# A change to a kernel

A Trainium2 kernel in raw Bass. Each change is traced through the code before it is run; then its result is given, and at the end why.

## The inputs

The reference program's inputs, by name, type and shape:

~~~text
x: float32 [32, 128, 128]
ctx_1024: float32 [32, 128, 128]
L0_xattn_Wq: float32 [128, 128]
L0_xattn_bq: float32 [128]
L0_xattn_Wk: float32 [128, 128]
L0_xattn_bk: float32 [128]
L0_xattn_Wv: float32 [128, 128]
L0_xattn_bv: float32 [128]
L0_xattn_Wo: float32 [128, 128]
L0_xattn_bo: float32 [128]
L0_ffn_conf_w: float32 [8, 128]
L0_ffn_conf_b: float32 [8]
L0_ffn_gate_w: float32 [8, 512, 128]
L0_ffn_up_w: float32 [8, 512, 128]
L0_ffn_down_w: float32 [8, 128, 512]
L0_ffn_wealth: float32 [8]
~~~

## The kernel

This version passes the check below. Parts that the changes do not touch are left out, as marked.

~~~python
from contextlib import ExitStack
import concourse.bass as bass
from concourse import mybir
ALU = mybir.AluOpType
ACT = mybir.ActivationFunctionType
AX_X = mybir.AxisListType.X
F32 = mybir.dt.float32
F16 = mybir.dt.float16
BF16 = mybir.dt.bfloat16
U32 = mybir.dt.uint32
I32 = mybir.dt.int32
P = 128
WSCALE = 64.0
EPS = 1e-5
def attention_moe_kernel(nc, x_tok, ctx_t, qk_pack, vo_pack, w_pack, out_tok):
    L, NB, D = x_tok.shape
    E, _, I3 = w_pack.shape
    I = I3 // 3
    H, HD = 16, D // 16
    UB = 4
    UNITS = NB // UB
    UT = UB * L
    CH = 64
    NCH = UB * L // CH
    RG = 4
    RJ = 2 * RG
    SPAN = L + CH
    IC = I // P
    HC = IC // 2
    TOP = 2
    NT = NB * L
    TB = 2
    TT = TB * P
    REGION = NT + TT
    ROW = D + 2
    BLOCKS = (NT * TOP + E * (P - 1)) // P
    SINGLES = E + 1
    PAIRS = -(-(BLOCKS - SINGLES) // TB)
    TILES = PAIRS + SINGLES
    FULL_UNITS = UNITS - 2
    FULL = (FULL_UNITS * UT * TOP - E * (TT - 1)) // TT
    LATER = TILES - FULL
    LATER_PAIRS = PAIRS - FULL
    SEGS = 2 * E
    FAR = 4.0 * NT
    assert L == P and D == P and E == UNITS and HD == 8 and L == 2 * CH
    with ExitStack() as ctx:
        def sb(name, shape, dt=F32):
            return ctx.enter_context(nc.sbuf_tensor(name, shape, dt))
        def sem(name):
            return ctx.enter_context(nc.semaphore(name))
        ident = sb("ident", [P, P])
        causal = sb("causal", [P, CH])
        headmask = sb("headmask", [P, 4])
        headsel = sb("headsel", [P, RG, 4])
        ones = sb("ones", [P, P])
        minus_half = sb("minus_half", [P, UB])
        zero = sb("zero", [P, UB])
        eps = sb("eps", [P, UB])
        carrier = sb("carrier", [P, 5])
        iota8 = sb("iota8", [P, E])
        qk_s = sb("qk_s", [P, 2 * P + 2])
        Wk_s, Wq_s, bk_c, bq_c = qk_s[:, 0:P], qk_s[:, P:2 * P], qk_s[:, 2 * P:2 * P + 1], qk_s[:, 2 * P + 1:2 * P + 2]
        vo_s = sb("vo_s", [P, 4 * P + 3 * E])
        Wv_s, Wo_s, bv_b, bo_b = (vo_s[:, k * P:(k + 1) * P] for k in range(4))
        confT, cb_b, wealth_b = (vo_s[:, 4 * P + k * E:4 * P + (k + 1) * E] for k in range(3))
        bq_neg, bk_neg = sb("bq_neg", [P, 1]), sb("bk_neg", [P, 1])
# ... lines 68 to 83 left out
        Z = sb("Z", [P, UT])
# ... lines 85 to 99 left out
        vdiff = sb("vdiff", [P, UB])
        vexp = sb("vexp", [P, UB])
        wts = sb("wts", [P, UB])
# ... lines 103 to 105 left out
        before = sb("before", [P, E], BF16)
# ... lines 107 to 115 left out
        token_rows = [sb(f"token_rows{i}", [P, UB, TOP, ROW]) for i in range(2)]
# ... lines 117 to 148 left out
        W = 3 * IC * P
        w_hi = sb("w_hi", [P, E * W], F16)
        w_lo = sb("w_lo", [P, E * W], F16)
        METAS = 8
# ... lines 153 to 161 left out
        def halves_of(held, n):
            dims = " ".join("abcd"[:len(held.shape) - 1])
            flat = held[:].rearrange(f"p {dims} -> p ({dims})").bitcast(F16)
            return [flat[:, j * 2 * W1:(j + 1) * 2 * W1] for j in range(n)]
# ... lines 166 to 171 left out
        BACK = UNITS // 2 * UB * TOP * P
        y_back = [w[:, 0:2 * BACK].bitcast(F32).rearrange("p (u b s d) -> p u b s d", u=UNITS // 2, b=UB, s=TOP)
                  for w in (w_hi, w_lo)]
        by_expert = nc.dram_tensor("by_expert", (E * REGION + TT, ROW), F32, kind="Internal").ap()
        by_expert_halves = by_expert.bitcast(F16)
        by_token = nc.dram_tensor("by_token", (NT * TOP, D), F32, kind="Internal").ap()
        low_banks = [ctx.enter_context(nc.psum_tensor(f"bank{i}", [P, 512], F32)) for i in range(2)]
        scores4 = ctx.enter_context(nc.psum_tensor("scores4", [P, RG, 512], F32))
        high_banks = [ctx.enter_context(nc.psum_tensor(f"bank{i}", [P, 512], F32)) for i in range(6, 8)]
# ... lines 181 to 224 left out
        row_id_done = sem("row_id_done")
        id_next = sem("id_next")
        lg_ps = sem("lg_ps")
        lg_done = sem("lg_done")
        lg_exp = sem("lg_exp")
        router = sem("router")
        top_done = sem("top_done")
        vdiff_done = sem("vdiff_done")
        vexp_act = sem("vexp_act")
        weights_done = sem("weights_done")
        rank_ps = sem("rank_ps")
        placing = sem("placing")
        before_done = sem("before_done")
        rows_to_done = sem("rows_to_done")
        dispatched = [sem(f"dispatched{i}") for i in range(2)]
        padded = sem("padded")
        count_ps = sem("count_ps")
        pad_at_done = sem("pad_at_done")
        full_ps = sem("full_ps")
# ... lines 244 to 258 left out
        y_stored = [sem(f"y_stored{i}") for i in range(4)]
        y_loaded = [sem(f"y_loaded{i}") for i in range(UNITS)]
        sum_done = sem("sum_done")
        out_done = sem("out_done")
        stored = sem("stored")
        block = ctx.enter_context(nc.Block())
        FULL_TABLE = 11
        TABLE = 22
        ROWS_AT = 19
        N_EARLY = 10
        N_MADE = 30
        def units(engine, body):
            for u in range(UNITS):
                body(u, u % 2)
        def tiles(engine, step, ahead=0):
            for i in range(TILES + ahead):
                step(i, i % 4)
        def size(i):
            return 1 if isinstance(i, int) and i >= PAIRS else TB
        def blocks(i):
            return TB * i if not isinstance(i, int) else TB * min(i, PAIRS) + max(0, i - PAIRS)
        def half_slot(i, q):
            return q if size(i) == TB else blocks(i) % 2
        def stored_before(i):
            return 16 * TB * (i // 4) if not isinstance(i, int) else 16 * sum(size(j) for j in range(i % 4, i, 4))
        def meta_free(i):
            return 16 * sum(size(j) for j in range(i % 4, i - METAS + 1, 4))
        def at_least(i, n):
            return not isinstance(i, int) or i >= n
        def before_end(i, n=TILES):
            return not isinstance(i, int) or i < n
        def tail_bank(u):
            return bank[4] if last(u) else bank[7]
        def first(u):
            return isinstance(u, int) and u == 0
        def last(u):
            return isinstance(u, int) and u == UNITS - 1
        @block.sync
        def _(sp):
            def load_unit(u, par):
                if not (isinstance(u, int) and u < 2):
                    sp.wait_ge(x_loaded[par], 16 * ((u - par) // 2) if isinstance(u, int) else 16 * (u // 2))
                sp.dma_start(x_all[:, bass.ds(u * UB, UB), :], x_tok[:, bass.ds(u * UB, UB), :]).then_inc(x_loaded[par], 16)
                if not (isinstance(u, int) and u < 2):
                    sp.wait_ge(v_ps, 2 * (u - 1))
                    sp.wait_ge(k_ps, u - 1)
                sp.dma_start(cT[par][:], ctx_t[:, bass.ds(u * NCH, NCH), :]).then_inc(ctx_loaded[par], 16)
            def load_w(u, par):
                if not (isinstance(u, int) and u < 2):
                    sp.wait_ge(wlo_done, 3 * (u - 1))
                sp.dma_start(w_raw[par][:], w_pack[bass.ds(u, 1), :, :].rearrange("o p (m i) -> p (o m) i", m=3)).then_inc(w_loaded[par], 16)
# ... lines 310 to 315 left out
            for u in range(2, UNITS):
                load_unit(u, u % 2)
                load_w(u, u % 2)
            sp.wait_ge(const_made, N_MADE)
            pad_rows = pad_row[:].unsqueeze(1).to_broadcast([P, TB, ROW])
            sp.dma_start(by_expert[E * REGION:E * REGION + TT, :].rearrange("(s p) r -> p s r", s=TB), pad_rows).then_inc(padded, 16)
            def pad():
                sp.wait_ge(pad_at_done, 1)
                for e in range(E):
                    at = sp.value_load(pad_at[0:1, e:e + 1], min_val=e * REGION, max_val=e * REGION + NT)
                    sp.dma_start(by_expert[bass.ds(at, TT), :].rearrange("(s p) r -> p s r", s=TB), pad_rows).then_inc(padded, 16)
# ... lines 327 to 345 left out
            SINGLE_AT = FULL + 1
            def load_single(j):
                if j == 0:
                    sp.wait_ge(table, TABLE)
                    sp.wait_ge(av_done, UB * UNITS)
                col = sp.value_load(cols_at[0:1, 1 + PAIRS + j:2 + PAIRS + j], min_val=0, max_val=(E - 1) * 3 * I)
                held = single_w[j]
                sp.dma_start(held[:, 0:W1], w_hi[:, bass.ds(col, W1)]).then_inc(single_loaded[j], 16)
                sp.dma_start(held[:, W1:2 * W1], w_lo[:, bass.ds(col, W1)]).then_inc(single_loaded[j], 16)
            def load_step(i, k):
                load_tile(i, k)
                for j in range(SINGLES):
                    if i == SINGLE_AT + 3 * j // 2:
                        load_single(j)
# ... lines 360 to 370 left out
        def _(pool):
            n_made = [0]
            def made(ins):
                ins.then_inc(const_made, 1)
                n_made[0] += 1
                pool.wait_ge(const_made, n_made[0])
            def rstd(mv_done, mv, ve, nm, ve_done, rs, rs_done, shift, shift_done, u):
                pool.wait_ge(mv_done, UB * (u + 1))
                pool.tensor_tensor(nm[:], zero[:], mv[:, :, 0], ALU.subtract).then_inc(ve_done, 1)
                pool.tensor_tensor(ve[:], mv[:, :, 1], eps[:], ALU.add).then_inc(ve_done, 1)
                pool.wait_ge(ve_done, 2 * u + 2)
                pool.tensor_tensor(rs[:], ve[:], minus_half[:], ALU.pow).then_inc(rs_done, 1)
                pool.wait_ge(rs_done, u + 1)
                pool.tensor_tensor(shift[:], nm[:], rs[:], ALU.mult).then_inc(shift_done, 1)
            def front(u):
                rstd(mv1_done, mv1, ve1, nm1, ve1_done, rstd1, rstd1_done, shift1, shift1_done, u)
            def tail(u):
                rstd(mv2_done, mv2, ve2, nm2, ve2_done, rstd2, rstd2_done, shift2, shift2_done, u)
            def tail_rows(u, par):
                pool.wait_ge(row_hi_done, u + 1)
                for s in range(TOP):
                    pool.tensor_tensor(row_halves[par][:, :, s, D:2 * D], x2hat[par][:], row_halves[par][:, :, s, 0:D], ALU.subtract).then_inc(row_lo_done, 1)
                if not first(u):
                    pool.wait_ge(id_next, u)
                pool.tensor_tensor(row_ids[par][:, :, :, D + 1], pair_id[:], unit_start[:], ALU.add).then_inc(row_id_done, 1)
            def dispatch(u, batches):
                if 0 in batches:
                    pool.wait_ge(row_lo_done, TOP * (u + 1))
                    pool.wait_ge(weights_done, TOP * (u + 1))
                    pool.wait_ge(rows_to_done, u + 1)
                    pool.wait_ge(row_id_done, u + 1)
                    pool.tensor_tensor(unit_start[:], unit_start[:], unit_ids[:], ALU.add).then_inc(id_next, 1)
                for b in batches:
                    for s in range(TOP):
                        pool.indirect_dma_start(by_expert, bass.IndirectOffsetOnAxis(ap=rows_to[u % 2][:, s, b:b + 1], axis=0),
                                                token_rows[u % 2][:, b, s, :], None).then_inc(dispatched[u % 2], 16)
            def body(u, par):
                if not last(u):
                    front(u + 1)
                else:
                    dispatch(u - 2, range(UB - 1))
                if not first(u):
                    tail(u - 1)
                if u >= 2 and not last(u):
                    dispatch(u - 2, range(UB - 1))
                if u >= 2:
                    dispatch(u - 2, range(UB - 1, UB))
                if not first(u):
                    tail_rows(u - 1, 1 - par)
            made(pool.memset(ones[:], 1.0))
            made(pool.affine_select(ident[:], ones[:], [[1, P]], ALU.is_equal, 0.0, base=0, channel_multiplier=-1))
            made(pool.memset(minus_half[:], -0.5))
            made(pool.memset(eps[:], EPS))
            made(pool.memset(zero[:], 0.0))
            front(0)
            made(pool.memset(causal[:], 1.0))
            for half in range(2):
                rows = slice(half * CH, half * CH + CH)
                made(pool.affine_select(causal[rows, :], causal[rows, :], [[1, CH]], ALU.is_ge, 0.0, base=0, channel_multiplier=-1))
            ones_h = ones[:, 0:H].rearrange("p (r j) -> p r j", r=RG)
            made(pool.affine_select(headsel[:], ones_h, [[-4 * HD, RG], [-HD, 4]], ALU.is_ge, 0.0, base=0, channel_multiplier=1))
            made(pool.affine_select(headsel[:], headsel[:], [[4 * HD, RG], [HD, 4]], ALU.is_ge, 0.0, base=HD - 1, channel_multiplier=-1))
            made(pool.iota(iota8[:], [[1, E]], base=0, channel_multiplier=0, allow_small_or_imprecise_dtypes=True))
            made(pool.memset(ones_b[:], 1.0))
            made(pool.affine_select(earlier[:], ones_b[:], [[1, P]], ALU.is_gt, 0.0, base=0, channel_multiplier=-1))
            made(pool.iota(region[:], [[REGION, E]], base=0, channel_multiplier=0, allow_small_or_imprecise_dtypes=True))
            made(pool.iota(pair_id[:], [[TOP * L, UB], [1, TOP]], base=0, channel_multiplier=TOP))
            made(pool.iota(full_no[:], [[TB, FULL]], base=0, channel_multiplier=0, allow_small_or_imprecise_dtypes=True))
            made(pool.memset(taken_to[:], 0.0))
# ... lines 440 to 450 left out
            made(pool.memset(pad_row[:, D + 1:D + 2], FAR))
            made(pool.tensor_copy(pad_row[:, D + 1:D + 2].bitcast(U32), pad_row[:, D + 1:D + 2]))
            units(pool, body)
            dispatch(UNITS - 2, range(UB - 1))
            tail(UNITS - 1)
            dispatch(UNITS - 2, range(UB - 1, UB))
            def tile_step(i, k):
                pool.wait_ge(y_done, blocks(i + 1))
                for s in range(size(i)):
                    pool.indirect_dma_start(by_token, bass.IndirectOffsetOnAxis(ap=row_number[:, i % METAS, s, 1:2], axis=0),
                                            y_sb[:, k, s, :], None, bounds_check=NT * TOP - 1,
                                            oob_is_err=False).then_inc(y_stored[k], 16)
                if i == 3:
                    tail_rows(UNITS - 1, (UNITS - 1) % 2)
                if 5 <= i < 5 + UB:
                    dispatch(UNITS - 1, [i - 5])
            tiles(pool, tile_step)
        @block.scalar
        def _(act):
            def weights(u, par, m):
                act.wait_ge(w_loaded[par], 16 * (u // 2) + 16)
                act.activation(w_hi[:, bass.ds(u * (3 * I) + m * I, I)], w_raw[par][:, m, :], ACT.Copy, scale=WSCALE).then_inc(whi_done, 1)
            def norm(dst, u, rs, shift, done):
                for b in range(UB):
                    act.activation(dst[:, b, :], x_all[:, bass.ds(u * UB + b, 1), :].rearrange("p o d -> p (o d)"),
                                   ACT.Identity, bias=shift[:, b:b + 1], scale=rs[:, b:b + 1]).then_inc(done, 1)
            def front_norm(u):
                act.wait_ge(shift1_done, u + 1)
                if not first(u):
                    act.wait_ge(xT_ps, u)
                norm(xhat, u, rstd1, shift1, xhat_done)
            def tail_norm(u, par):
                act.wait_ge(shift2_done, u + 1)
                if u >= 2:
                    act.wait_ge(row_lo_done, TOP * (u - 1))
                norm(x2hat[par], u, rstd2, shift2, x2hat_done)
            def front_copy_x(u):
                act.wait_ge(xT_ps, u + 1)
                act.activation(xT[:], bank[0][:], ACT.Copy).then_inc(xT_copied, 1)
            def front_exp(u, m):
                ps, ready, bneg = ((bank[1], k_ps, bk_neg), (bank[0], q_ps, bq_neg))[m]
                act.wait_ge(ready, u + 1)
                act.activation(expn[:, m, :], ps[:], ACT.Relu, bias=bneg[:], scale=-1.0).then_inc(neg_done, 1)
                act.wait_ge(neg_done, 2 * u + m + 1)
                act.activation(expn[:, m, :], expn[:, m, :], ACT.Exp, scale=-1.0).then_inc(exp_done, 1)
            def front_keys(u, par, js):
                act.wait_ge(qk_done, 2 * u + 1)
                if not (isinstance(u, int) and u < 2):
                    act.wait_ge(scores_ps, UB * (u - 1))
                for j in js:
                    act.activation(Kexp[par][:, :, j, :], kT[:].rearrange("p (c s) -> p c s", s=CH), ACT.Copy,
                                   scale=headmask[:, j:j + 1]).then_inc(kexp_done, 1)
            def off_scores(u, b):
                act.wait_ge(scores_ps, UB * u + b + 1)
                if b >= 2 or not first(u):
                    act.wait_ge(av_done, UB * u + b - 1)
                act.activation(Pm[:, b % 2, :, CH:L].rearrange("p (r j) t -> p r j t", r=RG),
                               score_groups[:, :, :, CH:L], ACT.Copy).then_inc(off_done, 1)
            def tail_x2(u, par):
                act.wait_ge(x2T_ps, u + 1)
                act.activation(x2T[:], tail_bank(u), ACT.Copy).then_inc(x2T_copied, 1)
            def tail_rows(u, par):
                act.wait_ge(x2hat_done, UB * (u + 1))
                if u >= 2:
                    act.wait_ge(dispatched[par], 16 * UB * TOP * (u // 2))
                act.activation(row_halves[par][:, :, :, 0:D], x2hat[par][:].unsqueeze(2).to_broadcast([P, UB, TOP, D]), ACT.Copy).then_inc(row_hi_done, 1)
            def tail_exp1(u):
                act.wait_ge(lg_ps, u + 1)
                act.activation(conf_e[:], tail_bank(u)[:, 0:UB * E].rearrange("p (b e) -> p b e", b=UB), ACT.Exp, scale=-1.0).then_inc(lg_exp, 1)
            def tail_exp2(u):
                act.wait_ge(vdiff_done, u + 1)
                act.activation(vexp[:], vdiff[:], ACT.Exp).then_inc(vexp_act, 1)
            def body(u, par):
                off_scores(u, 0)
                for m in range(3):
                    weights(u, par, m)
                if not last(u):
                    front_exp(u + 1, 0)
                    front_norm(u + 1)
                off_scores(u, 1)
                if not last(u):
                    front_keys(u + 1, 1 - par, range(2))
                    front_copy_x(u + 1)
                if not first(u):
                    tail_norm(u - 1, 1 - par)
                if not last(u):
                    front_exp(u + 1, 1)
                off_scores(u, 2)
                if not first(u):
                    tail_x2(u - 1, 1 - par)
                if not last(u):
                    front_keys(u + 1, 1 - par, range(2, 4))
                if not first(u):
                    tail_exp1(u - 1)
                off_scores(u, 3)
                if not first(u):
                    tail_exp2(u - 1)
                    tail_rows(u - 1, 1 - par)
# ... lines 549 to 555 left out
            def results(i, kk):
                act.wait_ge(y_ps, i + 1)
                act.wait_ge(meta_loaded[i % METAS], 16 * (i // METAS) + 16)
                if at_least(i, 4):
                    act.wait_ge(y_stored[kk], stored_before(i))
                for s in range(size(i)):
                    act.activation(y_sb[:, kk, s, :], bank[6 + kk % 2][:, s * P:(s + 1) * P], ACT.Copy,
                                   scale=row_meta[:, i % METAS, s, 0:1]).then_inc(y_done, 1)
            def silu_of(i, q):
                step = blocks(i) + q
                act.wait_ge(gate_ps, step + 1)
                if at_least(i, 1):
                    act.wait_ge(hid_done, step - 1)
                slot = half_slot(i, q)
                act.activation(silu[:, slot, :], bank[slot], ACT.Silu, scale=1.0 / WSCALE).then_inc(silu_done, 1)
            def high(i, k, q):
                act.wait_ge(hid_done, blocks(i) + q + 1)
                if at_least(i, 2):
                    act.wait_ge(y_ps, i - 1)
                slot = half_slot(i, q)
                act.activation(hid_hi[:, k % 2, slot, :], hid[:, slot, :], ACT.Copy).then_inc(hi_done, 1)
# ... lines 577 to 599 left out
        def _(dve):
            def stats(u, st, st_done):
                for b in range(UB):
                    dve.bn_stats(st[:, b, :], x_all[:, bass.ds(u * UB + b, 1), :].rearrange("p o d -> p (o d)")).then_inc(st_done, 1)
            def aggregate(mv, st, mv_done):
                for b in range(UB):
                    dve.bn_aggr(mv[:, b, :], st[:, b, :]).then_inc(mv_done, 1)
            def carry(i):
                dve.memset(carrier[:, i:i + 1], 0.0)
            def front_stats(u, par):
                dve.wait_ge(x_loaded[par], 16 * (u // 2) + 16)
                carry(0)
                stats(u, stats1, stats1_done)
            def front_aggregate(u):
                dve.wait_ge(stats1_done, UB * (u + 1))
                carry(1)
                aggregate(mv1, stats1, mv1_done)
            def tail_stats(u):
                dve.wait_ge(x1_done, u + 1)
                carry(2)
                stats(u, stats2, stats2_done)
            def tail_aggregate(u):
                dve.wait_ge(stats2_done, UB * (u + 1))
                carry(3)
                aggregate(mv2, stats2, mv2_done)
            def elu_k(u, par):
                dve.wait_ge(exp_done, 2 * u + 1)
                dve.scalar_tensor_tensor(kT[:], bank[1][:], bk_one[:], expn[:, 0, :], ALU.add, ALU.max).then_inc(qk_done, 1)
            def elu_q(u, par):
                dve.wait_ge(exp_done, 2 * u + 2)
                dve.scalar_tensor_tensor(qT[par][:], bank[0][:], bq_one[:], expn[:, 1, :], ALU.add, ALU.max).then_inc(qk_done, 1)
            def front_v(u, par):
                for half in range(2):
                    dve.wait_ge(v_ps, 2 * u + half + 1)
                    for a in range(2):
                        rows = slice(a * CH, a * CH + CH)
                        cs = slice(half * NCH // 2, (half + 1) * NCH // 2)
                        src = bank[1 - half][rows, :].rearrange("p (c g a k) -> p c g a k", g=RJ, a=2, k=HD)[:, :, :, a, :]
                        dst = Vexp[par][rows, cs, :, a * HD:(a + 1) * HD]
                        bvv = bv_b[rows, :].rearrange("p (g a k) -> p g a k", g=RJ, a=2)[:, :, a, :]
                        dve.tensor_tensor(dst, src, bvv.unsqueeze(1).to_broadcast([CH, NCH // 2, RJ, HD]), ALU.add).then_inc(vexp_done, 1)
            def front_z(u, par):
                if not first(u):
                    dve.wait_ge(o_done, u)
                for b in range(UB):
                    cols = slice(b * L, (b + 1) * L)
                    dve.tensor_tensor_scan(Z[:, cols], ones[:], qT[par][:, cols], 0.0, ALU.mult, ALU.add).then_inc(z_done, 1)
                dve.wait_ge(z_done, UB * (u + 1))
                dve.reciprocal(Z[:], Z[:]).then_inc(rz_done, 1)
            def mask_scores(u, b):
                dve.wait_ge(off_done, UB * u + b + 1)
                if b >= 2 or not first(u):
                    dve.wait_ge(av_done, UB * u + b - 1)
                for at in (0, L):
                    dve.tensor_tensor(Pm[:, b % 2, :, at:at + CH].rearrange("p (r j) t -> p r j t", r=RG),
                                      score_groups[:, :, :, at:at + CH],
                                      causal[:].unsqueeze(1).unsqueeze(1).to_broadcast([P, RG, 2, CH]), ALU.mult).then_inc(diag_done, 1)
            def tail_o(u, par):
                dve.wait_ge(av_done, UB * (u + 1))
                dve.wait_ge(rz_done, u + 1)
                dve.tensor_tensor(oT[:], bank[6][:], Z[:], ALU.mult).then_inc(o_done, 1)
            def tail_x1(u):
                dve.wait_ge(ao_ps, u + 1)
                xu = x_all[:, bass.ds(u * UB, UB), :]
                dve.tensor_tensor(xu, tail_bank(u).rearrange("p (b d) -> p b d", b=UB), xu, ALU.add).then_inc(x1_done, 1)
            ROUTER = 12
            def tail_bids(u):
                step = [ROUTER * u]
                def done(ins, wait=True):
                    ins.then_inc(router, 1)
                    step[0] = step[0] + 1
                    if wait:
                        dve.wait_ge(router, step[0])
                dve.wait_ge(lg_exp, u + 1)
                done(dve.tensor_scalar(conf[:], conf_e[:], 1.0, None, ALU.add))
                done(dve.reciprocal(conf_e[:], conf[:]))
                done(dve.tensor_tensor(bids[:], conf_e[:], wealth_b.unsqueeze(1).to_broadcast([P, UB, E]), ALU.mult))
                carry(4)
                for b in range(UB):
                    dve.max(top[:, b, :], bids[:, b, :]).then_inc(top_done, 1)
                dve.wait_ge(top_done, UB * (u + 1))
                dve.tensor_tensor(vdiff[:], top[:, :, 1], top[:, :, 0], ALU.subtract).then_inc(vdiff_done, 1)
            def tail_choose(u):
                step = [ROUTER * u + 3]
                def done(ins, wait=True):
                    ins.then_inc(router, 1)
                    step[0] = step[0] + 1
                    if wait:
                        dve.wait_ge(router, step[0])
                for b in range(UB):
                    done(dve.max_index(topi[:, b, :], top[:, b, :], bids[:, b, :]), wait=(b == UB - 1))
                for s in range(TOP):
                    done(dve.tensor_tensor(hot[:, s], iota8[:].unsqueeze(1).to_broadcast([P, UB, E]),
                                           topi[:, :, s:s + 1].to_broadcast([P, UB, E]), ALU.is_equal), wait=(s == 1))
                done(dve.tensor_tensor(chosen[:], hot[:, 0], hot[:, 1], ALU.add))
            def tail_weights(u):
                step = [ROUTER * u + 10]
                def done(ins):
                    ins.then_inc(router, 1)
                    step[0] = step[0] + 1
                    dve.wait_ge(router, step[0])
                dve.wait_ge(vexp_act, u + 1)
                done(dve.tensor_scalar(vdiff[:], vexp[:], 1.0, None, ALU.add))
                done(dve.reciprocal(wts[:], vdiff[:]))
                if u >= 2:
                    dve.wait_ge(dispatched[u % 2], 16 * UB * TOP * (u // 2))
                dve.tensor_scalar(token_rows[u % 2][:, :, 0, D], wts[:], 1.0 / WSCALE, None, ALU.mult).then_inc(weights_done, 1)
                dve.scalar_tensor_tensor(token_rows[u % 2][:, :, 1, D], wts[:], 1.0 / WSCALE, vexp[:], ALU.mult, ALU.mult).then_inc(weights_done, 1)
            def tail_place(u):
                dve.wait_ge(rank_ps, u + 1)
                dve.tensor_tensor(rank[:], tail_bank(u)[:, 64:64 + UB * E].rearrange("p (b e) -> p b e", b=UB),
                                  region[:].unsqueeze(1).to_broadcast([P, UB, E]), ALU.add).then_inc(placing, 1)
                dve.tensor_reduce(chosen_sum[:], chosen[:].rearrange("p b e -> p e b"), AX_X, ALU.add).then_inc(placing, 1)
                dve.wait_ge(placing, 3 * u + 2)
                dve.tensor_tensor(place[:], hot[:], rank[:].unsqueeze(1).to_broadcast([P, TOP, UB, E]), ALU.mult).then_inc(placing, 1)
                dve.tensor_tensor(before[:], before[:], chosen_sum[:], ALU.add).then_inc(before_done, 1)
                dve.wait_ge(placing, 3 * u + 3)
                with nc.allow_low_precision(reason="a row's number is a whole number, exact in any of the types"):
                    dve.tensor_reduce(rows_to[u % 2][:], place[:], AX_X, ALU.add).then_inc(rows_to_done, 1)
            def weights(u, par, m):
                dve.wait_ge(whi_done, 3 * u + m + 1)
                cols = bass.ds(u * (3 * I) + m * I, I)
                dve.scalar_tensor_tensor(w_lo[:, cols], w_raw[par][:, m, :], WSCALE, w_hi[:, cols], ALU.mult, ALU.subtract).then_inc(wlo_done, 1)
            n_full = [0]
            def full_entry(ins):
                ins.then_inc(full_table, 1)
                n_full[0] += 1
                dve.wait_ge(full_table, n_full[0])
            row_bits = P.bit_length() - 1
            def full_segments():
                dve.wait_ge(full_ps, 1)
                full_entry(dve.tensor_copy(full_u[:], bank[0][0:1, 0:E]))
                full_entry(dve.tensor_scalar(full_u[:], full_u[:], row_bits + 1, 1, ALU.logical_shift_right, ALU.logical_shift_left))
                full_entry(dve.tensor_copy(full[:], full_u[:]))
                full_entry(dve.tensor_tensor_scan(full_to[:], ones[0:1, 0:E], full[:], 0.0, ALU.mult, ALU.add))
                full_entry(dve.tensor_scalar(full_step[:], full[:], float(-P), float(REGION), ALU.mult, ALU.add))
            def full_tiles():
                each_full = [1, FULL, E]
                full_entry(dve.tensor_tensor(full_passed[:], full_no[:].unsqueeze(2).to_broadcast(each_full), full_to[:].unsqueeze(1).to_broadcast(each_full), ALU.is_ge))
                full_entry(dve.tensor_tensor(full_rows[:], full_passed[:], full_step[:].unsqueeze(1).to_broadcast(each_full), ALU.mult))
                full_entry(dve.tensor_reduce(full_row[:], full_rows[:], AX_X, ALU.add))
                full_entry(dve.scalar_tensor_tensor(row_at[:, 0:FULL], full_no[:], float(P), full_row[:], ALU.mult, ALU.add))
                full_entry(dve.tensor_reduce(full_col[:], full_passed[:], AX_X, ALU.add))
                full_entry(dve.tensor_scalar(cols_at[:, 1:1 + FULL], full_col[:], float(3 * I), None, ALU.mult))
                assert n_full[0] == FULL_TABLE, n_full[0]
            n_table = [0]
            def entry(ins):
                ins.then_inc(table, 1)
                n_table[0] += 1
                dve.wait_ge(table, n_table[0])
            def each(of_seg):
                return of_seg[:].unsqueeze(1).to_broadcast([1, LATER, SEGS])
            def table_taken():
                entry(dve.tensor_scalar(taken_to[:, 1:1 + E], full_to[:], float(TB * FULL), None, ALU.min))
                entry(dve.tensor_tensor(taken[:], taken_to[:, 1:1 + E], taken_to[:, 0:E], ALU.subtract))
                entry(dve.scalar_tensor_tensor(seg_base[:, 0:E], taken[:], float(P), seg_base[:, 0:E], ALU.mult, ALU.add))
            def table_segments():
                dve.wait_ge(count_ps, 1)
                entry(dve.tensor_scalar(blocks_u[:], tail_bank(UNITS - 1)[0:1, 96:96 + E], float(P - 1), None, ALU.add))
                dve.tensor_tensor(pad_at[:], tail_bank(UNITS - 1)[0:1, 96:96 + E], region[0:1, :], ALU.add).then_inc(pad_at_done, 1)
                entry(dve.tensor_scalar(seg_u[:, 0:E], blocks_u[:], row_bits + 1, 1, ALU.logical_shift_right, ALU.logical_shift_left))
                entry(dve.tensor_scalar(seg_u[:, E:SEGS], blocks_u[:], row_bits, 1, ALU.logical_shift_right, ALU.bitwise_and))
                entry(dve.tensor_copy(seg[:], seg_u[:]))
                entry(dve.tensor_tensor(seg[:, 0:E], seg[:, 0:E], taken[:], ALU.subtract))
            def table_steps():
                entry(dve.tensor_tensor_scan(seg_to[:], ones[0:1, 0:SEGS], seg[:], 0.0, ALU.mult, ALU.add))
                entry(dve.scalar_tensor_tensor(seg_base[:, E:SEGS], seg[:, 0:E], float(P), seg_base[:, 0:E], ALU.mult, ALU.add))
                entry(dve.tensor_tensor(seg_step[:], seg_base[:, 1:SEGS + 1], seg_base[:, 0:SEGS], ALU.subtract))
                entry(dve.scalar_tensor_tensor(seg_step[:], seg[:], float(-P), seg_step[:], ALU.mult, ALU.add))
                entry(dve.tensor_scalar(single_from[:], seg_to[:, E - 1:E], float(TB * LATER_PAIRS), None, ALU.min))
                entry(dve.tensor_tensor(block_at[:, LATER_PAIRS:LATER], single_no[:], single_from[:].to_broadcast([1, SINGLES]), ALU.add))
            def table_rows():
                entry(dve.tensor_tensor(passed[:], block_at[:].unsqueeze(2).to_broadcast([1, LATER, SEGS]), each(seg_to), ALU.is_ge))
                entry(dve.tensor_tensor(passed_by[:], passed[:], each(seg_step), ALU.mult))
                entry(dve.tensor_reduce(tile_row[:], passed_by[:], AX_X, ALU.add))
                entry(dve.scalar_tensor_tensor(tile_row[:], block_at[:], float(P), tile_row[:], ALU.mult, ALU.add))
            def table_columns():
                entry(dve.tensor_scalar(row_at[:, FULL:TILES], tile_row[:], seg_base[:, 0:1], float(E * REGION), ALU.add, ALU.min))
                assert n_table[0] == ROWS_AT, n_table[0]
                entry(dve.tensor_tensor(passed_by[:], passed[:], each(seg_cols), ALU.mult))
                entry(dve.tensor_reduce(tile_col[:], passed_by[:], AX_X, ALU.add))
                entry(dve.tensor_scalar(cols_at[:, 1 + FULL:1 + TILES], tile_col[:], float((E - 1) * 3 * I), None, ALU.min))
                assert n_table[0] == TABLE, n_table[0]
            def body(u, par):
                if not first(u):
                    tail_o(u - 1, 1 - par)
                if last(u):
                    full_segments()
                if not last(u):
                    front_stats(u + 1, 1 - par)
                    front_aggregate(u + 1)
                    front_v(u + 1, 1 - par)
                mask_scores(u, 0)
                if last(u):
                    full_tiles()
                if not first(u):
                    tail_x1(u - 1)
                    tail_stats(u - 1)
                    tail_aggregate(u - 1)
                if not last(u):
                    elu_k(u + 1, 1 - par)
                mask_scores(u, 1)
                front_z(u, par)
                mask_scores(u, 2)
                if not last(u):
                    elu_q(u + 1, 1 - par)
                for m in range(3):
                    weights(u, par, m)
                if not first(u):
                    tail_bids(u - 1)
                    tail_choose(u - 1)
                mask_scores(u, 3)
                if not first(u):
                    tail_weights(u - 1)
                    tail_place(u - 1)
            front_stats(0, 0)
            front_aggregate(0)
            dve.wait_ge(qk_loaded, 16)
            for b_c, b_n, b_1 in ((bk_c, bk_neg, bk_one), (bq_c, bq_neg, bq_one)):
                dve.tensor_scalar(b_n[:], b_c, -1.0, None, ALU.mult).then_inc(const_dve, 1)
                dve.tensor_scalar(b_1[:], b_c, 1.0, None, ALU.add).then_inc(const_dve, 1)
            for i in range(2):
                dve.memset(Vexp[i][:], 0.0)
            dve.wait_ge(const_made, N_EARLY)
            dve.tensor_reduce(headmask[:], headsel[:].rearrange("p r j -> p j r"), AX_X, ALU.add).then_inc(const_dve, 1)
            dve.wait_ge(const_dve, 5)
# ... lines 826 to 828 left out
            elu_q(0, 0)
            dve.wait_ge(const_made, N_MADE)
            units(dve, body)
            tail_o(UNITS - 1, (UNITS - 1) % 2)
            def hidden(i, k, q):
                step, slot = blocks(i) + q, half_slot(i, q)
                dve.wait_ge(silu_done, step + 1)
                dve.wait_ge(up_ps, step + 1)
                if at_least(i, 1):
                    dve.wait_ge(lo_done, step - 1)
                dve.scalar_tensor_tensor(hid[:, slot, :], bank[2 + slot], 1.0 / WSCALE, silu[:, slot, :],
                                         ALU.mult, ALU.mult).then_inc(hid_done, 1)
            def low(i, k, q):
                slot = half_slot(i, q)
                dve.wait_ge(hi_done, blocks(i) + q + 1)
                dve.tensor_tensor(hid_lo[:, k % 2, slot, :], hid[:, slot, :], hid_hi[:, k % 2, slot, :], ALU.subtract).then_inc(lo_done, 1)
            def tile_step(i, k):
# ... lines 846 to 853 left out
                        tail_bids(UNITS - 1)
                if i == 0:
                    tail_stats(UNITS - 1)
                    tail_aggregate(UNITS - 1)
                if i == 1:
                    table_taken()
                if i == 4:
                    tail_choose(UNITS - 1)
                if i == 6:
                    tail_weights(UNITS - 1)
                    tail_place(UNITS - 1)
                if i == 8:
                    table_segments()
                if i == 9:
                    table_steps()
                if i == 10:
                    table_rows()
                if i == 11:
                    table_columns()
# ... lines 873 to 880 left out
        def _(pe):
            def front_transpose_x(u):
                pe.wait_ge(xhat_done, UB * (u + 1))
                pe.wait_ge(vexp_done, 4 * u + 4)
                for b in range(UB):
                    ins = pe.transpose(bank[0][:, b * L:(b + 1) * L], xhat[:, b, :], ident[:])
                ins.then_inc(xT_ps, 1)
            def front_project_k(u, par):
                pe.wait_ge(vexp_done, 4 * u + 2)
                pe.matmul(bank[1], Wk_s, cT[par][:], start=True, stop=True).then_inc(k_ps, 1)
            def front_project_q(u):
                pe.wait_ge(xT_copied, u + 1)
                pe.matmul(bank[0], Wq_s, xT[:], start=True, stop=True).then_inc(q_ps, 1)
            def front_values(u, par, half):
                pe.wait_ge(ctx_loaded[par], 16 * (u // 2) + 16)
                if not first(u):
                    pe.wait_ge(qk_done, 2 * u - 1 + half)
                for c in range(half * NCH // 2, (half + 1) * NCH // 2):
                    ps = bank[1 - half][:, (c % 4) * P:(c % 4 + 1) * P]
                    for a in range(2):
                        ins = pe.matmul(ps[a * CH:(a + 1) * CH, :], cT[par][:, c, :], Wv_s, start=True, stop=True)
                ins.then_inc(v_ps, 1)
            def scores(u, par, b):
                if b == 0:
# ... lines 905 to 908 left out
                for j in range(2):
                    for h in range(2):
                        c = 2 * b + h
                        at, n = (0, L) if h == 0 else (L, CH)
                        for r in range(RG):
                            rows = slice(32 * r, 32 * r + 32)
                            ins = pe.matmul(scores4[:, r, j * SPAN + at:j * SPAN + at + n], Kexp[par][rows, c, 2 * j:2 * j + 2, :],
                                            qT[par][rows, c * CH:c * CH + n], start=(j == 0 and h == 0), stop=True, skip_group_check=True)
                ins.then_inc(scores_ps, 1)
            def values(u, par, b):
                if b == 0:
# ... lines 920 to 923 left out
                for h in range(2):
                    c = 2 * b + h
                    at, n = (0, L) if h == 0 else (L, CH)
                    for j in range(2):
                        for r in range(RG):
                            ins = pe.matmul(bank[6][32 * r:32 * r + 32, c * CH:c * CH + n], Vexp[par][:, c, 2 * r:2 * r + 2, :].rearrange("p g k -> p (g k)")[:, 16 * j:16 * j + 32],
                                            Pm[:, b % 2, 2 * r + j, at:at + n],
                                            start=(b == 0 and h == 0 and j == 0), stop=(h == 1 and j == 1), skip_group_check=True)
                ins.then_inc(av_done, 1)
            def full_count():
                pe.wait_ge(before_done, FULL_UNITS)
                pe.matmul(bank[0][:, 0:E], ones_b[:], before[:], start=True, stop=True).then_inc(full_ps, 1)
            def tail_out(u):
                if not first(u):
                    pe.wait_ge(rows_to_done, u)
                pe.matmul(tail_bank(u).rearrange("p (b d) -> p b d", b=UB), ones[0:1, :], bo_b[0:1, :].unsqueeze(1).to_broadcast([1, UB, P]),
                          start=True, stop=False, skip_group_check=True)
                pe.wait_ge(o_done, u + 1)
                for b in range(UB):
                    ins = pe.matmul(tail_bank(u)[:, b * P:(b + 1) * P], oT[:, b * L:(b + 1) * L], Wo_s, start=False, stop=True, skip_group_check=True)
                ins.then_inc(ao_ps, 1)
            def tail_x2(u, par):
                pe.wait_ge(x2hat_done, UB * (u + 1))
                for b in range(UB):
                    ins = pe.transpose(tail_bank(u)[:, b * L:(b + 1) * L], x2hat[par][:, b, :], ident[:])
                ins.then_inc(x2T_ps, 1)
            def tail_logits(u):
                pe.wait_ge(x2T_copied, u + 1)
                pe.matmul(tail_bank(u)[:, 0:UB * E].rearrange("p (b e) -> p b e", b=UB), ones[0:1, :], cb_b[0:1, :].unsqueeze(1).to_broadcast([1, UB, E]),
                          start=True, stop=False, skip_group_check=True)
                for b in range(UB):
                    ins = pe.matmul(tail_bank(u)[:, b * E:(b + 1) * E], x2T[:, b * L:(b + 1) * L], confT, start=False, stop=True, skip_group_check=True)
                ins.then_inc(lg_ps, 1)
            def tail_rank(u):
                pe.wait_ge(router, 12 * u + 10)
                if not first(u):
                    pe.wait_ge(before_done, u)
                ps = tail_bank(u)[:, 64:64 + UB * E]
                pe.matmul(ps, earlier[:], chosen[:].rearrange("p b e -> p (b e)"), start=True, stop=False, skip_group_check=True)
                for b in range(UB - 1):
                    pe.matmul(ps[:, (b + 1) * E:].rearrange("p (n e) -> p n e", e=E), ones_b[:],
                              chosen[:, b:b + 1, :].to_broadcast([P, UB - 1 - b, E]), start=False, stop=False, skip_group_check=True)
                pe.matmul(ps.rearrange("p (b e) -> p b e", b=UB), ones_b[:], before[:].unsqueeze(1).to_broadcast([P, UB, E]),
                          start=False, stop=True, skip_group_check=True).then_inc(rank_ps, 1)
            def body(u, par):
                if last(u):
                    full_count()
                if not first(u):
                    tail_out(u - 1)
                if not last(u):
                    front_project_k(u + 1, 1 - par)
                scores(u, par, 1)
                values(u, par, 0)
                if not last(u):
                    front_transpose_x(u + 1)
                    front_project_q(u + 1)
                scores(u, par, 2)
                if not first(u):
                    tail_x2(u - 1, 1 - par)
                values(u, par, 1)
                if u < UNITS - 2:
                    front_values(u + 2, par, 0)
                if not first(u):
                    tail_logits(u - 1)
                scores(u, par, 3)
                values(u, par, 2)
                if not first(u):
                    tail_rank(u - 1)
                if u < UNITS - 2:
                    front_values(u + 2, par, 1)
                values(u, par, 3)
                if not last(u):
                    scores(u + 1, 1 - par, 0)
# ... lines 997 to 1007 left out
            pe.wait_ge(const_dve, 5)
            pe.wait_ge(const_made, N_MADE)
            units(pe, body)
            def all_count():
                pe.wait_ge(before_done, UNITS)
                pe.matmul(tail_bank(UNITS - 1)[:, 96:96 + E], ones_b[:], before[:], start=True, stop=True).then_inc(count_ps, 1)
            def weights_of(i, col, at):
                if i < PAIRS:
                    return w_hi[:, bass.ds(col + at, P)], w_lo[:, bass.ds(col + at, P)]
                held = single_w[i - PAIRS]
                return held[:, at:at + P], held[:, W1 + at:W1 + at + P]
            def gate_up(i, k, col):
# ... lines 1020 to 1025 left out
                for q in range(size(i)):
# ... lines 1027 to 1029 left out
                    for m, ready in ((0, gate_ps), (1, up_ps)):
                        for c in range(per):
# ... lines 1032 to 1035 left out
                            ins = pe.matmul(ps, low, x_hi, start=False, stop=True, skip_group_check=True)
                        ins.then_inc(ready, 1)
            def down(i, k, col):
                pe.wait_ge(lo_done, blocks(i + 1))
# ... lines 1040 to 1045 left out
                for c in range(IC):
                    high, low = weights_of(i, col, 2 * I + c * P)
                    slot = half_slot(i, c // per)
                    for s in range(size(i)):
# ... lines 1050 to 1053 left out
                        ins = pe.matmul(ps, hid_lo[:, k % 2, slot, h], high, start=False, stop=(c == IC - 1), skip_group_check=True)
                ins.then_inc(y_ps, 1)
            def load_cols(i, n):
                _, cols = nc.values_load_multi_w_load_instructions(
                    cols_at[0:1, bass.ds(i, n + 1)], engines=(mybir.EngineType.PE,), min_val=0, max_val=(E - 1) * 3 * I,
                    skip_runtime_bounds_check_because="the table holds min(column, (E - 1) * 3 * I)")
                return cols
# ... lines 1061 to 1078 left out
            def single_step(i, col):
                gate_up(i, i % 4, None)
                down(i - 1, (i - 1) % 4, col)
            TURN = 8
# ... lines 1083 to 1093 left out
def kernel(**inputs):
# ... lines 1095 to 1101 left out
    def rows(name):
        return _np.broadcast_to(g[name][None, :], (width, g[name].shape[0]))
# ... lines 1104 to 1116 left out
    for name, a in layout.items():
        a = _np.ascontiguousarray(a)
        arrays[f"in_{name}_dram"] = a
        args.append(nc.dram_tensor(f"in_{name}_dram", a.shape, _mybir.dt.from_np(a.dtype), kind="ExternalInput").ap())
    args.append(nc.dram_tensor("out_dram", (length, n, width), _mybir.dt.float32, kind="ExternalOutput").ap())
# ... lines 1122 to 1125 left out
~~~

## The check

Each version is built for the chip and then run in the instruction-level simulator with its race detector on. The run must end, and the outputs must be finite and agree with the reference within bounds. A version can fail by a data race, a semaphore race, a deadlock, NaN or inf, wrong values, a read of memory that it has not written, or a refusal by the build. The simulator fills memory that was never written with NaN and refuses most reads of bytes that still belong to an earlier tile. The race detector takes semaphore waits and drains, with what follows from them, as order. Queue order serves between TensorE's matmuls and transposes, except in the row-tile case below; on another engine it does not order a compute instruction's write after an earlier compute instruction's read, whatever the distance. It also counts as data races, when nothing orders them, two engines on one PSUM bank and 32-partition quadrant, reads included; two matmuls from different row tiles of one tiling mode into one bank and quadrant; and two Pool instructions in which different Q7 cores both read or both write the same 16 partitions, the cores being counted from each operand's start partition. A wait on an engine's compute instruction covers its earlier compute instructions. Most reads of SBUF or PSUM bytes last written under another tensor's name are refused, padding included.

## Change 1, to the kernel above

~~~diff
--- before.py
+++ after.py
@@ -55,6 +55,9 @@
         headsel = sb("headsel", [P, RG, 4])
         ones = sb("ones", [P, P])
         minus_half = sb("minus_half", [P, UB])
+        minus_one = sb("minus_one", [P, UB])
+        per_scale = sb("per_scale", [P, UB])
+        vsum = sb("vsum", [P, UB])
         zero = sb("zero", [P, UB])
         eps = sb("eps", [P, UB])
         carrier = sb("carrier", [P, 5])
@@ -231,6 +234,8 @@
         top_done = sem("top_done")
         vdiff_done = sem("vdiff_done")
         vexp_act = sem("vexp_act")
+        vsum_done = sem("vsum_done")
+        wts_done = sem("wts_done")
         weights_done = sem("weights_done")
         rank_ps = sem("rank_ps")
         placing = sem("placing")
@@ -265,8 +270,8 @@
         FULL_TABLE = 11
         TABLE = 22
         ROWS_AT = 19
-        N_EARLY = 10
-        N_MADE = 30
+        N_EARLY = 12
+        N_MADE = 32
         def units(engine, body):
             for u in range(UNITS):
                 body(u, u % 2)
@@ -386,6 +391,17 @@
                 rstd(mv1_done, mv1, ve1, nm1, ve1_done, rstd1, rstd1_done, shift1, shift1_done, u)
             def tail(u):
                 rstd(mv2_done, mv2, ve2, nm2, ve2_done, rstd2, rstd2_done, shift2, shift2_done, u)
+            def tail_weights(u, par):
+                pool.wait_ge(vexp_act, u + 1)
+                pool.tensor_tensor(vsum[:], vexp[:], ones[:, 0:UB], ALU.add).then_inc(vsum_done, 1)
+                pool.wait_ge(vsum_done, u + 1)
+                pool.tensor_tensor(wts[:], vsum[:], minus_one[:], ALU.pow).then_inc(wts_done, 1)
+                pool.wait_ge(wts_done, u + 1)
+                if u >= 2:
+                    pool.wait_ge(dispatched[par], 16 * UB * TOP * (u // 2))
+                pool.tensor_tensor(token_rows[par][:, :, 0, D], wts[:], per_scale[:], ALU.mult).then_inc(weights_done, 1)
+                pool.wait_ge(weights_done, TOP * u + 1)
+                pool.tensor_tensor(token_rows[par][:, :, 1, D], token_rows[par][:, :, 0, D], vexp[:], ALU.mult).then_inc(weights_done, 1)
             def tail_rows(u, par):
                 pool.wait_ge(row_hi_done, u + 1)
                 for s in range(TOP):
@@ -416,11 +432,14 @@
                 if u >= 2:
                     dispatch(u - 2, range(UB - 1, UB))
                 if not first(u):
+                    tail_weights(u - 1, 1 - par)
                     tail_rows(u - 1, 1 - par)
             made(pool.memset(ones[:], 1.0))
             made(pool.affine_select(ident[:], ones[:], [[1, P]], ALU.is_equal, 0.0, base=0, channel_multiplier=-1))
             made(pool.memset(minus_half[:], -0.5))
             made(pool.memset(eps[:], EPS))
+            made(pool.memset(minus_one[:], -1.0))
+            made(pool.memset(per_scale[:], 1.0 / WSCALE))
             made(pool.memset(zero[:], 0.0))
             front(0)
             made(pool.memset(causal[:], 1.0))
@@ -462,6 +481,8 @@
                                             oob_is_err=False).then_inc(y_stored[k], 16)
                 if i == 3:
                     tail_rows(UNITS - 1, (UNITS - 1) % 2)
+                if i == 4:
+                    tail_weights(UNITS - 1, (UNITS - 1) % 2)
                 if 5 <= i < 5 + UB:
                     dispatch(UNITS - 1, [i - 5])
             tiles(pool, tile_step)
@@ -519,6 +540,8 @@
                 act.activation(conf_e[:], tail_bank(u)[:, 0:UB * E].rearrange("p (b e) -> p b e", b=UB), ACT.Exp, scale=-1.0).then_inc(lg_exp, 1)
             def tail_exp2(u):
                 act.wait_ge(vdiff_done, u + 1)
+                if not first(u):
+                    act.wait_ge(weights_done, TOP * u)
                 act.activation(vexp[:], vdiff[:], ACT.Exp).then_inc(vexp_act, 1)
             def body(u, par):
                 off_scores(u, 0)
@@ -662,7 +685,7 @@
                 dve.wait_ge(ao_ps, u + 1)
                 xu = x_all[:, bass.ds(u * UB, UB), :]
                 dve.tensor_tensor(xu, tail_bank(u).rearrange("p (b d) -> p b d", b=UB), xu, ALU.add).then_inc(x1_done, 1)
-            ROUTER = 12
+            ROUTER = 10
             def tail_bids(u):
                 step = [ROUTER * u]
                 def done(ins, wait=True):
@@ -692,19 +715,6 @@
                     done(dve.tensor_tensor(hot[:, s], iota8[:].unsqueeze(1).to_broadcast([P, UB, E]),
                                            topi[:, :, s:s + 1].to_broadcast([P, UB, E]), ALU.is_equal), wait=(s == 1))
                 done(dve.tensor_tensor(chosen[:], hot[:, 0], hot[:, 1], ALU.add))
-            def tail_weights(u):
-                step = [ROUTER * u + 10]
-                def done(ins):
-                    ins.then_inc(router, 1)
-                    step[0] = step[0] + 1
-                    dve.wait_ge(router, step[0])
-                dve.wait_ge(vexp_act, u + 1)
-                done(dve.tensor_scalar(vdiff[:], vexp[:], 1.0, None, ALU.add))
-                done(dve.reciprocal(wts[:], vdiff[:]))
-                if u >= 2:
-                    dve.wait_ge(dispatched[u % 2], 16 * UB * TOP * (u // 2))
-                dve.tensor_scalar(token_rows[u % 2][:, :, 0, D], wts[:], 1.0 / WSCALE, None, ALU.mult).then_inc(weights_done, 1)
-                dve.scalar_tensor_tensor(token_rows[u % 2][:, :, 1, D], wts[:], 1.0 / WSCALE, vexp[:], ALU.mult, ALU.mult).then_inc(weights_done, 1)
             def tail_place(u):
                 dve.wait_ge(rank_ps, u + 1)
                 dve.tensor_tensor(rank[:], tail_bank(u)[:, 64:64 + UB * E].rearrange("p (b e) -> p b e", b=UB),
@@ -810,7 +820,6 @@
                     tail_choose(u - 1)
                 mask_scores(u, 3)
                 if not first(u):
-                    tail_weights(u - 1)
                     tail_place(u - 1)
             front_stats(0, 0)
             front_aggregate(0)
@@ -860,7 +869,6 @@
                 if i == 4:
                     tail_choose(UNITS - 1)
                 if i == 6:
-                    tail_weights(UNITS - 1)
                     tail_place(UNITS - 1)
                 if i == 8:
                     table_segments()
@@ -955,7 +963,7 @@
                     ins = pe.matmul(tail_bank(u)[:, b * E:(b + 1) * E], x2T[:, b * L:(b + 1) * L], confT, start=False, stop=True, skip_group_check=True)
                 ins.then_inc(lg_ps, 1)
             def tail_rank(u):
-                pe.wait_ge(router, 12 * u + 10)
+                pe.wait_ge(router, 10 * u + 10)
                 if not first(u):
                     pe.wait_ge(before_done, u)
                 ps = tail_bank(u)[:, 64:64 + UB * E]
~~~

### Trace

1. The diff, hunk by hunk.
 - New SBUF tiles `minus_one`, `per_scale` and `vsum`, each [P, 4] fp32 (16 bytes per partition).
 - New semaphores `vsum_done` and `wts_done`.
 - `N_EARLY` 10 to 12 and `N_MADE` 30 to 32.
 - Pool gains `tail_weights(u, par)`, which touches `vexp`, `vsum`, `wts`, `token_rows[par]` column D and `weights_done`.
 - Pool's `body` calls it before `tail_rows`, and `tile_step` calls it at `i == 4`.
 - Two memsets go in before `zero`.
 - ACT's `tail_exp2` gains a wait `weights_done >= TOP * u`.
 - `ROUTER` 12 to 10, and PE's `tail_rank` waits on `10 * u + 10`.
 - The DVE `tail_weights` and both its calls are removed.

2. Constants. The `made` calls run ones 1, ident 2, minus_half 3, eps 4, minus_one 5, per_scale 6, zero 7, causal 8, its two halves 9 and 10, headsel 11 and 12. DVE reads `headsel` after `const_made >= 12`, which matches. Two more calls make 32. Pool itself waits after each memset, so `minus_one` and `per_scale` are written before their reads. The new tiles hold 48 bytes per partition, which is small.

3. Router counts. `tail_bids` makes 3 increments. `tail_choose` makes 4 for `max_index`, 2 for `hot` and 1 for `chosen`, so 7. For u=0 the count ends at 10, for u=1 it starts at 10 and its choose starts at 13 and ends at 20, and for u=7 it ends at 80. PE waits for 10, 20, ..., 80. Each is reached exactly by the `chosen` instruction of that unit.

4. Operand legality and values. All new Pool operands are fp32 in SBUF over 128 partitions from partition 0, so no two Q7 cores share a group of 16. `ALU.pow` on two tensors is already used in `rstd`. `vexp` is exp(second - top), at most 1, so `vsum` lies in (1, 2] and pow(-1) is its reciprocal. Column D of s=0 becomes 1/(64(1+v)) and of s=1 that times v. Both equal the removed formulas up to rounding.

5. Pool hazards on its own tiles. Is the read of `vsum` after its write? `pool.wait_ge(vsum_done, u + 1)` says so. The next write of `vsum` at u+1 follows the wait on `wts_done`, which covers its reader. `wts` is next written after `weights_done >= 2u+1`, which its reader increments. The read of `token_rows[par][:, :, 0, D]` follows the same wait. All increments of `weights_done` come from Pool in order.

6. `vexp` between ACT and Pool. ACT's write at u=3 waits for `weights_done >= 6`, which both of Pool's instructions at u=2 must have met. All Pool reads of the previous value come at or before that increment. This closes.

7. `vdiff`. The removed DVE block waited for `vexp_act` before writing `vdiff`. Does DVE now overwrite it in `tail_bids(u+1)` while ACT still reads it? `tail_bids(u+1)` begins with `dve.wait_ge(lg_exp, u + 2)`. That increment is ACT's `tail_exp1(u+1)`, one body after `tail_exp2(u)`, and a wait on an engine's compute instruction covers its earlier compute instructions. Ordered.

8. Deadlock. In body 3 ACT's `tail_exp2(2)` needs `weights_done >= 4`, from Pool's `tail_weights(1)` in body 2. That needs `vexp_act >= 2`, from ACT's `tail_exp2(1)` in body 2. The chain goes backward, with no cycle. Pool's `dispatched[par]` wait at u=3 is 128, from `dispatch(1)`, issued in body 3 while `tail_weights(3)` stands in body 4. At u=7 it is 384, from units 1, 3 and 5, with unit 5 issued in body 7. At tile step 4 Pool waits for `vexp_act >= 8`. The ACT step that issues it is in lines left out. Formerly DVE needed it by its step 6, while ACT's `results` needs Pool's store of tile 5 only at tile 9, so no cycle shows.

9. Waits that left with the removed DVE block: `vexp_act >= u+1`, the two router waits, and, for u >= 2, `dve.wait_ge(dispatched[u % 2], 16 * UB * TOP * (u // 2))`. The last stood just before `tail_place(u)` in DVE order. What else did it guard? `tail_place(u)` writes `rows_to[u % 2][:]`, while `dispatch(u - 2)` gives `rows_to[u % 2][:, s, b:b + 1]` as the offsets of its indirect DMAs. It was the printed DVE wait for those DMAs to finish reading.

10. Take u=2. Pool issues `dispatch(0)` in body 2: eight DMAs that read `rows_to[0]` and increment `dispatched[0]` to 128. DVE's `tail_place(2)` in body 3 writes `rows_to[0]`. Which waits reach it?
 - `rank_ps >= 3` comes from PE's `tail_rank(2)`, which waits on `router >= 30` and `before_done >= 2`, both DVE's.
 - PE's `tail_x2(2)` waits on `x2hat_done`, from ACT's `tail_norm(2)`, which waits on `shift2_done >= 3` and `row_lo_done >= 2`. These are Pool compute instructions, and neither says that a DMA has completed.
 - `lg_exp >= 3` and `off_done >= 16` come from ACT before its `tail_rows(2)` in body 3, the ACT instruction that waits on `dispatched[0] >= 128`.
 - ACT's earlier `tail_rows(1)` has u < 2 and no such wait.
 - The new Pool wait on `dispatched[0] >= 128` is in `tail_weights(2)`, late in body 3. No printed wait of DVE in that body depends on it.
 - `placing` is DVE's own.
 So no chain reaches the DVE write from the completion of `dispatch(0)`.

11. Middle trip u=5: `dispatch(3)` is issued in body 5, and `tail_place(5)` writes `rows_to[1]` in body 6. ACT's `tail_exp2(5)` takes a wait on `weights_done >= 10`, which covers Pool's `dispatched[0] >= 256`, units 0 and 2 only, the other parity. DVE no longer waits on `vexp_act` anyway. The gap repeats.

12. Could Pool's issue order close it? Pool's `tail(u)` stands after `dispatch(u - 2)` in its queue and reaches DVE through ACT and PE. In the Trainium skill's DMA engines page, the ordering an author has is the completion semaphore at its full count. The skill does not say that the offset tile is free once the DMA is issued. If the offsets count as read by Pool at issue, the order would hold; that is the one open point.

13. Other reads under the lost wait. Column D of `token_rows` is now written by Pool after its own `dispatched` wait. `row_halves` is guarded in ACT's `tail_rows`. Column D+1 is written by Pool after `row_hi_done`, behind that ACT wait. Only `rows_to` is uncovered.

14. Weighing. Arithmetic, counts and progress hold. The finding is the DVE write of `rows_to[u % 2]` against the offset reads of the indirect DMAs two units earlier, unordered for u=2 to u=6. The forecast is a data race there, with a pass left possible if the offset read is taken to end at issue.

Verdict before the run: it fails with a data race (chance of passing: 22 in 100).

### Result

The version failed with a data race.

~~~text
RaceCondition: Single-core race (core 0)
WRITE(rows_to0) without proper synchronization with prior op READ(rows_to0) that updates dispatched0 to 16, but this WRITE only waited on dispatched0 >= 0.
Prior Instruction I-1443 :  PL DMACopy out=[dt.float32@by_expert_set:[[130, 35072], [1, 130]]] in=[dt.float32@token_rows0_set:[[1040, 128], [1, 130]], dt.uint32@rows_to0_set:[[8, 128], [1, 1]], R[Pool_last_index_1441]] queue=qPoolDynamic mode=Copy oob_is_err=True cce_op=AluOpType.bypass single_packet=False ant_dge_precooked=False  update:S[dispatched0]+=16
Current Instruction I-3533 : DVE TensorReduce wait:S[placing]>=9 out=[dt.uint32@rows_to0_set:[[8, 128], [1, 8]]] in=[dt.float32@place_set:[[64, 128], [8, 8], [1, 8]]] op=AluOpType.add axis=AxisListType.X  update:S[rows_to_done]++1
~~~

## Trying a fix

Steps 9 and 10 found this fault. `placing` >= 9 marks `tail_place(2)` writing `rows_to0`; the prior read is the first DMA of `dispatch(0)`, bringing `dispatched0` to 16. DVE waited only for 0. It needs the full 128 back, directly in DVE's `tail_place`.

~~~diff
--- before.py
+++ after.py
@@ -717,4 +717,6 @@
                 done(dve.tensor_tensor(chosen[:], hot[:, 0], hot[:, 1], ALU.add))
             def tail_place(u):
+                if u >= 2:
+                    dve.wait_ge(dispatched[u % 2], 16 * UB * TOP * (u // 2))
                 dve.wait_ge(rank_ps, u + 1)
                 dve.tensor_tensor(rank[:], tail_bank(u)[:, 64:64 + UB * E].rearrange("p (b e) -> p b e", b=UB),
~~~

The wait counts all eight DMAs of every earlier unit of the same parity, so all offset reads precede the write. Later increments come from `dispatch(u)`, which waits for `rows_to_done` from this very block, so the count is safe. For u=2 the DMAs are issued in body 2 and the wait stands in body 3; for u=7 they are issued in body 7, so no cycle arises. The remaining risk is in the left-out tile steps and their router counts. Chance of passing: 88 in 100.

The patched version passed the check.

The run confirms that the restored DVE wait removes the reported race and that no deadlock or semaphore race follows in the check; the patched version was not run on a chip. It cures the fault and keeps the weight arithmetic on Pool. At the head of `tail_place` it also holds back the writes of `rank`, `chosen_sum`, `place` and `before`, which do not need it; directly before the `tensor_reduce` into `rows_to` would do.

## Why change 1 failed

The deciding rule comes from the message: the offset tile counts as read by the indirect DMA until its semaphore arrives. The Trainium skill's page on DMA engines agrees in general that the completion semaphore is the ordering an author has. Before the change, the wait in DVE's `tail_weights` covered the later write in queue order. Whether a chip would be harmed is unclear and not run: it depends on when Pool's descriptor generation finishes reading the offsets.

The trace in hindsight. The forecast was right, and by the real cause; steps 9 and 10 decided it. The result settles the open point of step 12: the checker does not end the offset read at issue. Step 8's remark on tile step 4 leans on left-out ACT lines; the patched version keeps that placement and ended, so no deadlock there.

To carry over. When a block that holds a semaphore wait moves to another engine, list every later access that relied on that wait, on the old engine or on an engine that waits for it. Include writes to offset tiles that indirect DMAs read, not just the buffers the moved block itself writes.
